# A change to a kernel

A Trainium2 kernel in raw Bass for eight cores. Each change is traced through the code before it is run; then its result is given, and at the end why.

## The inputs

The reference program's inputs, by name, type and shape, before any split over the cores:

~~~text
L0_attn_x: float32 [2, 1024, 128]
L0_attn_qkv_w: float32 [128, 384]
L0_attn_qkv_b: float32 [384]
L0_attn_w1w: float32 [128, 64]
L0_attn_w2w: float32 [128, 64]
L0_attn_r1w: float32 [128, 64]
L0_attn_r2w: float32 [128, 64]
L0_attn_memv_w: float32 [128, 128]
L0_attn_memv_b: float32 [128]
L0_attn_memg_w: float32 [128, 16]
L0_attn_memg_b: float32 [16]
L0_attn_mem_scale: float32 [16]
L0_attn_out_w: float32 [128, 128]
L0_attn_out_b: float32 [128]
L0_ffn_Wg: float32 [128, 8]
L0_ffn_W1: float32 [8, 128, 512]
L0_ffn_b1: float32 [8, 512]
L0_ffn_W2: float32 [8, 512, 128]
L0_ffn_b2: float32 [8, 128]
L1_attn_q_w: float32 [128, 128]
L1_attn_q_b: float32 [128]
L1_attn_k_w: float32 [128, 128]
L1_attn_k_b: float32 [128]
L1_attn_v_w: float32 [128, 128]
L1_attn_v_b: float32 [128]
L1_attn_o_w: float32 [128, 128]
L1_attn_o_b: float32 [128]
L1_ffn_ln1_g: float32 [128]
L1_ffn_ln1_b: float32 [128]
L1_ffn_Wqkv: float32 [128, 384]
L1_ffn_bqkv: float32 [384]
L1_ffn_Wo: float32 [128, 128]
L1_ffn_bo: float32 [128]
L1_ffn_ln2_g: float32 [128]
L1_ffn_ln2_b: float32 [128]
L1_ffn_gate_w: float32 [128, 8]
L1_ffn_W1: float32 [8, 128, 512]
L1_ffn_b1: float32 [8, 512]
L1_ffn_W2: float32 [8, 512, 128]
L1_ffn_b2: float32 [8, 128]
L1_ffn_rW1: float32 [128, 512]
L1_ffn_rb1: float32 [512]
L1_ffn_rW2: float32 [512, 128]
L1_ffn_rb2: float32 [128]
L1_ffn_coef_w: float32 [128, 2]
L1_ffn_coef_b: float32 [2]
~~~

## The kernel

This version passes the check below. Parts that the changes do not touch are left out, as marked.

~~~python
from contextlib import ExitStack
import numpy as np
import concourse.bass as bass
from concourse import mybir
ALU = mybir.AluOpType
ACT = mybir.ActivationFunctionType
AX_X = mybir.AxisListType.X
F32 = mybir.dt.float32
BF16 = mybir.dt.bfloat16
F32R = mybir.dt.float32r
P = 128
BATCH, SEQ, DIM = 2, 1024, 128
# ... lines 13 to 19 left out
EXPERTS, FFN = 8, 512
# ... lines 21 to 25 left out
ALL, OWN, QUARTER = range(NT), range(TB), range(TB, TB + QT)
# ... lines 27 to 36 left out
EPS = 1e-5
# ... lines 38 to 43 left out
WARM = 96
# ... lines 45 to 51 left out
VEC = {"f0_b1": 0, "f1_b1": 32, "rb1": 64, "a0_b": 68, "f1_b": 71, "ln1_g": 74, "ln1_b": 75, "ln2_g": 76,
       "ln2_b": 77, "a1_qb": 78, "a1_kb": 79}
# ... lines 54 to 58 left out
def quads(tiles):
    return [tiles[at:at + 4] for at in range(0, len(tiles), 4)]
def offsets(cols):
    out, at = {}, 0
# ... lines 63 to 73 left out
        self.kind = kind
# ... lines 75 to 77 left out
        self.normed = range(QUARTER.stop) if kind == "quarter" else self.key_tiles
        self.out_tiles = QUARTER if kind == "quarter" else self.key_tiles
# ... lines 80 to 121 left out
        last = self.jobs * self.H - 1
# ... lines 123 to 151 left out
        last = max(m for m, e in enumerate(events) if e[0] == "max")
# ... lines 153 to 165 left out
def build(nc, d, out):
    co, nconst = offsets(CONST_COLS)
    mo, nmask = offsets(MASK_COLS)
    CAUSAL, FULL, WINDOW, SHARE = (Mode(kind) for kind in ("causal", "full", "window", "quarter"))
    with ExitStack() as ctx:
        q_dram = nc.dram_tensor("q_stack_dram", (HEADS, ROWS, SEQ), BF16, kind="Internal").ap()
        k_dram = nc.dram_tensor("k_stack_dram", (HEADS, ROWS, PADDED), BF16, kind="Internal").ap()
        def sb(name, shape, dt=F32):
            return ctx.enter_context(nc.sbuf_tensor(name, shape, dt))
        def ps(name, shape):
            return ctx.enter_context(nc.psum_tensor(name, shape, F32))
        def sem(name):
            return ctx.enter_context(nc.semaphore(name))
        X = sb("X", [P, NT, DIM])
        LX = sb("LX", [P, NT, DIM])
        XN = sb("XN", [P, NT, DIM])
        XT = sb("XT", [P, BATCH, PADDED])
        stats = sb("stats", [P, NT, 6])
        mv = sb("mv", [P, NT, 2])
        spread = sb("spread", [P, NT, 2])
        rstd = sb("rstd", [P, NT, 2])
        const = sb("const", [P, nconst])
        nhalf = nmask - mo["later_key"][0]
# ... lines 189 to 192 left out
        halves = sb("halves", [P, 2, P + nhalf], BF16)
        vec_rows = sb("vec_rows", [P, P])
        vec = sb("vec", [P, P])
        b2_0 = sb("b2_0", [WARM, DIM])
        b2_1 = sb("b2_1", [WARM, DIM])
# ... lines 198 to 201 left out
        ident, identb = C("ident"), M("ident")
# ... lines 203 to 212 left out
        out_bias = sb("out_bias", [P, 3, DIM])
        mem_bias = sb("mem_bias", [P, MEM_W])
        a1_vb = sb("a1_vb", [P, DIM])
        vb_wide = sb("vb_wide", [P, 2, P])
        in_window = sb("in_window", [P, 2])
        gate_w = sb("gate_w", [P, EXPERTS + WARM])
        f0_gate, f1_gate = gate_w[:, 0:EXPERTS], gate_w[:, EXPERTS:2 * EXPERTS]
        coef_w = gate_w[:, 2 * EXPERTS:2 * EXPERTS + 2]
# ... lines 221 to 223 left out
        a1_raw = LX_all[:, 1536:2048].rearrange("p (a b) -> p a b", a=4)
        a1_w = sb("a1_w", [P, 4, DIM])
        W1 = [sb(f"W1_{k}", [P, FFN]) for k in range(2)]
        W2 = [sb(f"W2_{k}", [P, FC, DIM]) for k in range(2)]
# ... lines 228 to 234 stand in the diff
        pick2 = sb("pick2", [P, NT, EXPERTS])
# ... lines 236 to 240 left out
        coef = sb("coef", [P, EXPERTS + 1, NT])
        mem_tok = sb("mem_tok", [P, NT, MEM_W])
        memval = mem_tok[:, :, 0:DIM]
        memval_rows = mem_tok[0:WARM].rearrange("e t c -> e (t c)")
        coefT = memval_rows[0:EXPERTS + 1, :]
# ... lines 246 to 250 left out
        V = sb("V", [P, BATCH * HEADS, TB, DH])
# ... lines 252 to 259 left out
        ctx.enter_context(nc.sbuf_tensor("attention_or_experts", [P, 3 * NT * HEADS * LINE + NT * P], F32))
        VW = VW_all[:, 0:BATCH * HEADS * 2 * TB * DH].rearrange("p (b u d) -> p b u d", b=BATCH * HEADS, u=2 * TB)
# ... lines 262 to 272 left out
        negparts = sb("negparts", [P, 2 * PARTS * TB], BF16)
# ... lines 274 to 279 stand in the diff
        Lw, Lr, sq = (VW_all[:, k * n_line:(k + 1) * n_line].rearrange("p (t h c) -> p t h c", t=NT, h=HEADS)
# ... lines 281 to 299 left out
        pV, pU = ([pX[:, m * BLK:(m + 1) * BLK] for m in ms] for ms in (range(2), range(2, 6)))
# ... lines 301 to 307 stand in the diff
        vec_done = sem("vec_done")
        v_ready, v_free = sem("v_ready"), sem("v_free")
        s_ready, s_free = sem("s_ready"), sem("s_free")
        dve_step, pool_step = sem("dve_step"), sem("pool_step")
        var_ready, std_ready = sem("var_ready"), sem("std_ready")
        xn_ready, xt_ready = sem("xn_ready"), sem("xt_ready")
        gate_in, gate_exp = sem("gate_in"), sem("gate_exp")
        picks_ready, coef_ready, coefT_ready = sem("picks_ready"), sem("coef_ready"), sem("coefT_ready")
        w1_in, w2_in = ([sem(f"{name}_{k}") for k in range(2)] for name in ("w1_in", "w2_in"))
        h_ready, gelu_done = sem("h_ready"), sem("gelu_done")
        y_done, y_free = sem("y_done"), sem("y_free")
        bias1_ready = sem("bias1_ready")
# ... lines 320 to 336 left out
        bias_wide, out_bias_ready, biased = sem("bias_wide"), sem("out_bias_ready"), sem("biased")
# ... lines 338 to 346 left out
        LOADS = [
# ... lines 348 to 356 stand in the diff
            (vec_rows[68:71, :], d["L0_attn_qkv_b"].rearrange("(c p) -> c p", p=P)),
# ... lines 358 to 360 left out
            (vec_rows[76:77, :], d["L1_ffn_ln2_g"].unsqueeze(0)),
# ... lines 362 to 367 stand in the diff
            (out_bias[:, 1, :], rows_of("L1_ffn_bo", DIM)),
            (out_bias[:, 2, :], rows_of("L1_attn_o_b", DIM)),
# ... lines 370 to 387 left out
            (a1_raw[:, 0, :], d["L1_attn_q_w"]),
            (a1_raw[:, 1, :], d["L1_attn_k_w"]),
# ... lines 390 to 396 stand in the diff
            "full": dict(w=f1_qkv[:, :], wo=f1_out[:, :], qb=VEC["f1_b"], kb=VEC["f1_b"] + 1, ob=1),
            "window": dict(w=a1_w[:, 0:3, :].rearrange("p a b -> p (a b)"), wo=a1_w[:, 3, :], qb=VEC["a1_qb"],
# ... lines 399 to 404 stand in the diff
        def heads_of(t, mode):
# ... lines 406 to 410 left out
        def tiles_of(a, tiles):
            return a[:, tiles[0]:tiles[-1] + 1]
# ... lines 413 to 436 left out
        block = ctx.enter_context(nc.Block())
        @block.sync
        def _(sp):
            n = Count()
            for q, quad in enumerate(quads(ALL)):
                sp.dma_start(tiles_of(X, quad), tiles_of(x_tok, quad)).then_inc(x_loaded[q], 16)
# ... lines 443 to 454 stand in the diff
                    else:
                        first, second = d["L1_ffn_rW1"], d["L1_ffn_rW2"]
                    if n.w[k]:
                        sp.wait_ge(w1_split[k], n.w[k])
                    sp.dma_start(W1[k][:, :], first).then_inc(w1_in[k], 16)
                    if n.w[k]:
# ... lines 461 to 467 stand in the diff
                    if which:
                        return Kp, K_GROUPS, K_PART, KS, k_dram, b, PADDED
                    return Qp, Q_GROUPS, Q_PART, QS, q_dram, 1 if mode.kind == "quarter" else b, mode.QW
                def copy(j, which):
                    k = j % BUFFERS
                    parts, groups, _, dst, _, src, w = held(which, j)
# ... lines 474 to 513 left out
                for what, j, x in mode.schedule():
# ... lines 515 to 524 left out
                    elif what == "scores" and x == mode.H - 1 and j + BUFFERS < mode.jobs:
                        sp.wait_ge(st_ready, n.g + mode.H * (j + 1))
                        sp.wait_ge(parts_ready, n.parts + 2 * (2 * (j + BUFFERS) // HEADS) + 2)
# ... lines 528 to 531 left out
                for k in range(BUFFERS):
# ... lines 533 to 543 stand in the diff
                    stacks(arg)
                    experts(1, arg.out_tiles)
            sp.wait_ge(x_final, 1)
            sp.dma_start(out_tok, tiles_of(X, QUARTER)).then_inc(out_stored, 16)
            sp.wait_ge(out_stored, 16)
# ... lines 549 to 551 left out
            def link(ins):
                n.step += 1
                ins.then_inc(pool_step, 1)
                pool.wait_ge(pool_step, n.step)
# ... lines 556 to 651 left out
        def _(pe):
            n = Count()
            def v_bank():
                k = n.v
                n.v += 1
                pe.wait_ge(v_free, k + 1)
                return pV[k % 2]
            def s_bank():
                k = n.s
                n.s += 1
                pe.wait_ge(s_free, k + 1)
                return pO[k % 2][:, :]
            def turn4(src):
                bank = s_bank()
                for q, a in enumerate(src):
                    ins = pe.transpose(bank[:, q * P:(q + 1) * P], a, ident)
                ins.then_inc(s_ready, 1)
            def norm_turn(tiles):
                for quad in quads(tiles):
                    n.xn += 1
                    n.xt += 1
                    pe.wait_ge(xn_ready, n.xn)
# ... lines 674 to 688 stand in the diff
                    for which, pick in enumerate((pick1b, pick2b)):
                        bank = v_bank()
                        pe.matmul(bank[:, 0:len(tiles) * EXPERTS], M("before"),
                                  tiles_of(pick, tiles).rearrange("p t e -> p (t e)"),
                                  start=True, stop=False, skip_group_check=True)
# ... lines 694 to 704 left out
                        for m, (w, src, t, to) in enumerate(adds):
                            k = len(to)
                            ins = pe.matmul(bank[:, to[0] * EXPERTS:(to[-1] + 1) * EXPERTS].rearrange("p (t e) -> p t e", t=k),
# ... lines 708 to 730 stand in the diff
                    for m, (wp, xp) in enumerate(((0, 0), (0, 1), (1, 0))):
# ... lines 732 to 744 left out
            def first_up(tiles):
                pe.wait_ge(x_split, n.xs + 1)
                n.w[0] += 1
                pe.wait_ge(w1_split[0], n.w[0])
# ... lines 749 to 769 stand in the diff
                down(units[-1][0] % 2, n.u - 1, width)
                pe.wait_ge(y_free, n.u + 2)
            def project(mode):
# ... lines 773 to 813 left out
            def wide_bias():
                pe.wait_ge(bias_wide, 2)
                bank = v_bank()
                for m, wo in enumerate((a0_out, f1_out)):
                    ins = pe.matmul(bank[:, m * P:(m + 1) * P], vb_wide[:, m, :], wo[:, :], start=True, stop=True)
                ins.then_inc(v_ready, 1)
# ... lines 820 to 915 left out
            def attention(mode):
# ... lines 917 to 919 left out
                U, H = mode.U, mode.H
# ... lines 921 to 974 left out
            def out_proj(mode):
                a = ATTN_OF[mode.kind]
                if mode.kind == "causal":
                    pe.wait_ge(ao_ready, 1)
                for quad in quads(mode.out_tiles):
                    turn4([heads_of(t, mode).rearrange("p h d -> p (h d)") for t in quad])
                for quad in quads(mode.out_tiles):
                    n.aot += 1
                    pe.wait_ge(aot_ready, n.aot)
                    bank = v_bank()
# ... lines 985 to 1018 stand in the diff
            n = Count()
            act.sem_inc(s_free, 2)
            act.sem_inc(gelu_done, FC)
            act.wait_ge(first_loaded, 16 * FIRST)
            act.activation(masks[:, :], mask_in[:, :], ACT.Copy).then_inc(consts_done, 1)
            def s_take():
                k = n.s
# ... lines 1026 to 1038 stand in the diff
                        ins = act.activation(dst, bank, ACT.Copy)
                    else:
                        ins = act.activation(dst, bank, ACT.Identity, scale=vec[:, gb:gb + 1], bias=vec[:, gb + 1:gb + 2])
                    ins.then_inc(s_free, 1)
# ... lines 1043 to 1049 stand in the diff
                if layer:
# ... lines 1051 to 1067 stand in the diff
                    act.wait_ge(h_ready, FC * u + (c + 1))
# ... lines 1069 to 1085 stand in the diff
                a = ATTN_OF[mode.kind]
                for m, (which, b, at, width, _) in enumerate(mode.projections):
                    bias = a["kb"] if which else a["qb"]
                    act.wait_ge(v_ready, v0 + m + 1)
                    bank = pV[(v0 + m) % 2][:, 0:width]
                    act.activation(parts_of(which, b, at, width)[0], bank, ACT.Identity,
                                   bias=vec[:, bias:bias + 1]).then_inc(first_part, 1)
# ... lines 1093 to 1121 left out
            def attention(mode):
                H = mode.H
# ... lines 1124 to 1143 left out
            def out_proj(mode):
                for quad in quads(mode.out_tiles):
                    bank = s_take()
                    act.activation(AOT[:, quad[0] * P:(quad[-1] + 1) * P], bank[:, 0:len(quad) * P], ACT.Copy)\
                       .then_inc(s_free, 1)
                    act.wait_ge(s_free, n.s + 2)
                    act.sem_inc(aot_ready, 1)
            def memory():
                act.wait_ge(sig_in, 1)
                act.activation(gates[:, :, :], gates[:, :, :], ACT.Sigmoid).then_inc(sig_out, 1)
                for which in range(2):
                    act.wait_ge(norm_in, which + 1)
                    act.activation(norm[:, :, :], norm[:, :, :], ACT.Sqrt).then_inc(norm_out, 1)
# ... lines 1157 to 1179 stand in the diff
                    attention(arg)
                    if arg is CAUSAL:
# ... lines 1182 to 1188 stand in the diff
                    norm_turn(arg.out_tiles, VEC["ln2_g"])
                    gate(1, arg.out_tiles)
                    experts(1, arg.out_tiles)
        @block.vector
        def _(dve):
            n = Count()
            def link(ins):
                n.step += 1
                ins.then_inc(dve_step, 1)
                dve.wait_ge(dve_step, n.step)
            def v_take():
                k = n.v
# ... lines 1201 to 1233 stand in the diff
                found, rank = tiles_of(g[2], tiles), tiles_of(s1[:, 11], tiles)
                link(dve.tensor_reduce(m, src, AX_X, ALU.max))
                link(dve.tensor_tensor(found, src, bc(m, EXPERTS), ALU.is_equal))
                link(dve.tensor_tensor(found, found, C("rank").unsqueeze(1).broadcast_to([P, len(tiles), EXPERTS]), ALU.mult))
# ... lines 1238 to 1248 stand in the diff
                both = bank[:, 0:len(seen) * step].rearrange("p (t e) -> p t e", t=len(seen))
# ... lines 1250 to 1259 left out
                coefs = coef[:, 0:EXPERTS, tiles[0]:tiles[-1] + 1].rearrange("p e t -> p t e")
# ... lines 1261 to 1274 left out
                else:
# ... lines 1276 to 1290 left out
                    for which, (pick, w) in enumerate(((pick1, w1), (pick2, w2))):
                        bank = v_take()
                        kept = tiles_of(g[2 + which], tiles)
                        dve.scalar_tensor_tensor(kept.rearrange("p t e -> p (t e)"), bank[:, 0:len(tiles) * EXPERTS],
                                                 float(CAPACITY), tiles_of(pick, tiles).rearrange("p t e -> p (t e)"),
                                                 ALU.is_lt, ALU.mult).then_inc(v_free, 1)
# ... lines 1297 to 1308 stand in the diff
                for r, t in enumerate(block):
                    ins = dve.scalar_tensor_tensor(X[:, t, :], pO[u % 2][:, r * P:(r + 1) * P], coef[:, e, t:t + 1],
                                                   X[:, t, :], ALU.mult, ALU.add)
                ins.then_inc(y_free, 1)
# ... lines 1313 to 1321 stand in the diff
                    link(dve.tensor_copy(XS[0][:, b, 0:w], x))
                    dve.tensor_tensor(XS[1][:, b, 0:w], x, XS[0][:, b, 0:w].bitcast(F32), ALU.subtract).then_inc(x_split, 1)
            def split_w1(k):
# ... lines 1325 to 1329 left out
                dve.tensor_tensor(W1S[k][1][:, :], W1[k][:, :], W1S[k][0][:, :].bitcast(F32), ALU.subtract).then_inc(w1_split[k], 1)
# ... lines 1331 to 1341 stand in the diff
                    for b, block in enumerate(blocks):
# ... lines 1343 to 1345 left out
                        elif not single and b == len(blocks) // 4 and e < last:
# ... lines 1347 to 1352 stand in the diff
                    bank = v_take()[:, 0:width]
# ... lines 1354 to 1356 left out
                    bias = a["kb"] if which else a["qb"]
# ... lines 1358 to 1445 left out
            def out_proj(mode):
                n.jobs += 1
                dve.wait_ge(biased, n.jobs)
                for quad in quads(mode.out_tiles):
                    bank = v_take()[:, 0:len(quad) * P]
                    x4, lx4, x1 = (tiles_of(a, quad).rearrange("p t c -> p (t c)") for a in (X, LX, XN))
                    if mode.kind in ("full", "quarter"):
                        dve.tensor_tensor(x1, bank, lx4, ALU.add).then_inc(v_free, 1)
                        dve.wait_ge(v_free, n.v + 2)
                        link(dve.scalar_tensor_tensor(x4, x1, 0.5, x4, ALU.mult, ALU.add))
                    else:
                        dve.tensor_tensor(x4, bank, x4, ALU.add).then_inc(v_free, 1)
                dve.wait_ge(v_free, n.v + 2)
# ... lines 1459 to 1483 left out
            def memory_gate():
                dve.wait_ge(mem_taken, 3 * NT)
                dve.sem_inc(sig_in, 1)
                dve.wait_ge(sig_out, 2)
                link(dve.tensor_tensor(score_in[:, :, :], score_in[:, :, :], gates[:, :, :], ALU.mult))
                link(dve.tensor_reduce(gated[:, :], score_in[:, :, :], AX_X, ALU.add))
                link(dve.tensor_scalar(gated[:, :], gated[:, :], 1.0 / HEADS, None, ALU.mult))
            def add_memory():
                for t in range(NT):
                    a = heads_of(t, CAUSAL)
                    ins = dve.scalar_tensor_tensor(a, memval[:, t, :].rearrange("p (h d) -> p h d", h=HEADS),
                                                   gated[:, t:t + 1], a, ALU.mult, ALU.add)
                link(ins)
                dve.sem_inc(ao_ready, 1)
            def select_quarter():
                mine = tiles_of(X, QUARTER)
                for q in range(SHARES):
                    theirs = X[:, q * QT:(q + 1) * QT, :]
                    pick = C("quarter")[:, q:q + 1]
                    if q == 0:
                        link(dve.tensor_scalar(mine, theirs, pick, None, ALU.mult))
                    else:
                        link(dve.scalar_tensor_tensor(mine, theirs, pick, mine, ALU.mult, ALU.add))
            dve.sem_inc(v_free, 2)
            dve.sem_inc(y_free, 2)
            dve.sem_inc(y_done, 2)
# ... lines 1510 to 1554 stand in the diff
        'L0_attn_out_b', 'L0_ffn_Wg', 'L0_ffn_W1', 'L0_ffn_b1', 'L0_ffn_W2', 'L0_ffn_b2', 'L1_attn_q_w', 'L1_attn_q_b',
# ... lines 1556 to 1560 left out
    at = np.arange(P)
# ... lines 1562 to 1613 left out
~~~

## The check

Each version is built for the chip and then run in the instruction-level simulator with its race detector on. The run must end, and the outputs must be finite and agree with the reference within bounds. A version can fail by a data race, a semaphore race, a deadlock, NaN or inf, wrong values, a read of memory that it has not written, or a refusal by the build. The simulator fills memory that was never written with NaN and refuses most reads of bytes that still belong to an earlier tile. The race detector takes semaphore waits and drains, with what follows from them, as order. Queue order serves between TensorE's matmuls and transposes, except in the row-tile case below; on another engine it does not order a compute instruction's write after an earlier compute instruction's read, whatever the distance. It also counts as data races, when nothing orders them, two engines on one PSUM bank and 32-partition quadrant, reads included; two matmuls from different row tiles of one tiling mode into one bank and quadrant; and two Pool instructions in which different Q7 cores both read or both write the same 16 partitions, the cores being counted from each operand's start partition. A wait on an engine's compute instruction covers its earlier compute instructions. Most reads of SBUF or PSUM bytes last written under another tensor's name are refused, padding included.

## Change 1, to the kernel above

~~~diff
--- before.py
+++ after.py
@@ -228,7 +228,6 @@
         bias1 = [sb(f"bias1_{k}", [P, FC]) for k in range(2)]
         hidden_all = sb("hidden", [P, 2, FC, BLK])
         hidden = [hidden_all[:, k] for k in range(2)]
-        halves_in = hidden_all[:, 0].rearrange("p c b -> p (c b)")[:, 0:2 * (P + nhalf)].rearrange("p (s f) -> p s f", s=2)
         logits = sb("logits", [P, NT, EXPERTS])
         g = [sb(f"gate_{k}", [P, NT, EXPERTS]) for k in range(4)]
         pick1 = sb("pick1", [P, NT, EXPERTS])
@@ -274,6 +273,7 @@
         max_rows = [sb(f"max_rows_{k}", [2 * PARTS * TB, P], BF16) for k in range(2)]
         rden = [sb(f"rden_{k}", [P, TB, 2]) for k in range(2)]
         AO = sb("AO", [P, TB, BATCH * HEADS, DH])
+        halves_in = AO[:, :, :, :].rearrange("p t h d -> p (t h d)")[:, 0:2 * (P + nhalf)].rearrange("p (s f) -> p s f", s=2)
         pts = hidden_all[:, :, :, :].rearrange("p k c b -> p (k c b)")\
             .rearrange("p (t g h c) -> p t g h c", t=NT, g=4, h=HEADS)
         n_line = NT * HEADS * LINE
@@ -301,7 +301,8 @@
         pP = [pX[:, 2 * m * BLK:2 * (m + 1) * BLK].rearrange("p (h f) -> p h f", h=2) for m in range(RING)]
         pO = [ps(f"pO_{k}", [P, BLK]) for k in range(2)]
         first_loaded = sem("first_loaded")
-        loaded = sem("loaded")
+        loaded, vec_loaded = sem("loaded"), sem("vec_loaded")
+        halves_done, a1_done = sem("halves_done"), sem("a1_done")
         x_loaded = [sem(f"x_loaded_{q}") for q in range(len(quads(ALL)))]
         set_up = sem("set_up")
         consts_done = sem("consts_done")
@@ -348,9 +349,6 @@
             (const[:, :], d["consts"][:, 0:nconst]),
             (mask_in[:, :], d["mask_consts"][:, 0:nmask]),
             (f0_gate, d["L0_ffn_Wg"]),
-            (f1_gate, d["L1_ffn_gate_w"]),
-            (coef_w, d["L1_ffn_coef_w"]),
-            (b2_0[0:EXPERTS, :], d["L0_ffn_b2"]),
             (vec_rows[0:32, :], d["L0_ffn_b1"].rearrange("e (c p) -> (e c) p", p=P)),
             (vec_rows[32:64, :], d["L1_ffn_b1"].rearrange("e (c p) -> (e c) p", p=P)),
             (vec_rows[64:68, :], d["L1_ffn_rb1"].rearrange("(c p) -> c p", p=P)),
@@ -362,6 +360,9 @@
             (vec_rows[77:78, :], d["L1_ffn_ln2_b"].unsqueeze(0)),
             (vec_rows[78:79, :], d["L1_attn_q_b"].unsqueeze(0)),
             (vec_rows[79:80, :], d["L1_attn_k_b"].unsqueeze(0)),
+            (f1_gate, d["L1_ffn_gate_w"]),
+            (coef_w, d["L1_ffn_coef_w"]),
+            (b2_0[0:EXPERTS, :], d["L0_ffn_b2"]),
             (b2_1[0:EXPERTS, :], d["L1_ffn_b2"]),
             (b2_1[EXPERTS:EXPERTS + 1, :], d["L1_ffn_rb2"].unsqueeze(0)),
             (out_bias[:, 0, :], rows_of("L0_attn_out_b", DIM)),
@@ -390,7 +391,7 @@
             (a1_raw[:, 2, :], d["L1_attn_v_w"]),
             (a1_raw[:, 3, :], d["L1_attn_o_w"]),
         ]
-        FIRST = 6
+        FIRST, VECTORS = 3, 14
         PLAN = [("moe", ALL), ("attn", CAUSAL), ("moe", OWN), ("l1", FULL), ("attn", WINDOW), ("l1", SHARE)]
         ATTN_OF = {
             "causal": dict(w=a0_qk[:, :], wo=a0_out[:, :], qb=VEC["a0_b"], kb=VEC["a0_b"] + 1, ob=0),
@@ -399,6 +400,15 @@
                            kb=VEC["a1_kb"], ob=2),
         }
         ATTN_OF["quarter"] = ATTN_OF["full"]
+        def SIDE(layer, tiles):
+            blocks = quads(tiles)
+            at = len(blocks)
+            out = {}
+            for q, quad in enumerate(blocks):
+                out[at + 2 * q], out[at + 2 * q + 1] = ("coefs", quad), ("b2", quad)
+            if tiles is ALL:
+                out[at + 2 * len(blocks)], out[at + 2 * len(blocks) + 2] = "a1", "bias"
+            return out
         def tile_cols(t, shift=0):
             at = WIN + t % TB * P + shift
             return XT[:, t // TB, at:at + P]
@@ -443,12 +453,13 @@
             sp.wait_ge(set_up, 1)
             for dst, src in LOADS[:FIRST]:
                 sp.dma_start(dst, src).then_inc(first_loaded, 16)
-            for dst, src in LOADS[FIRST:]:
-                sp.dma_start(dst, src).then_inc(loaded, 16)
-            def experts(layer, tiles):
+            for dst, src in LOADS[FIRST:VECTORS]:
+                sp.dma_start(dst, src).then_inc(vec_loaded, 16)
+            def experts(layer, tiles, since=0, until=None):
                 w1, w2 = d[f"L{layer}_ffn_W1"], d[f"L{layer}_ffn_W2"]
                 nblk = len(quads(tiles))
-                for e in range(EXPERTS + layer):
+                last = EXPERTS + layer if until is None else until
+                for e in range(since, last):
                     k = e % 2
                     if e < EXPERTS:
                         first, second = w1[e], w2[e]
@@ -461,7 +472,8 @@
                         sp.wait_ge(y_done, n.u + 2 + nblk * max(e - 1, 0))
                     sp.dma_start(W2[k][:, :, :], second.rearrange("(c p) o -> p c o", p=P)).then_inc(w2_in[k], 16)
                     n.w[k] += 1
-                n.u += nblk * (EXPERTS + layer)
+                if last == EXPERTS + layer:
+                    n.u += nblk * last
             def stacks(mode):
                 def held(which, j):
                     b = 2 * j // HEADS
@@ -533,11 +545,14 @@
                     sp.wait_ge(stack_in[k], 16 * n.loads[k])
                 for k in range(2):
                     sp.wait_ge(rows_in[k], 16 * n.rows[k])
+            experts(0, ALL, 0, 2)
+            for dst, src in LOADS[VECTORS:]:
+                sp.dma_start(dst, src).then_inc(loaded, 16)
             for kind, arg in PLAN:
                 if kind == "moe":
                     if arg is OWN:
                         sp.wait_ge(mem_taken, 3 * NT)
-                    experts(0, arg)
+                    experts(0, arg, 0 if arg is OWN else 2)
                 elif kind == "attn":
                     stacks(arg)
                 else:
@@ -674,15 +689,21 @@
                     turn4([XN[:, t, :] for t in quad])
             def wait_xt():
                 pe.wait_ge(xt_ready, n.xt)
-            def gate(layer, seen, tiles):
-                wait_xt()
+            def norm_gate(layer, seen, tiles):
                 bank = v_bank()
                 step, at = (LOGITS1, EXPERTS) if layer else (EXPERTS, 0)
-                for i, t in enumerate(seen):
-                    ins = pe.matmul(bank[:, i * step:i * step + WARM], tile_cols(t), gate_w[:, at:at + WARM], start=True, stop=True)
+                before, all_quads = n.xt, quads(seen)
+                for q in range(len(all_quads) + 1):
+                    if q < len(all_quads):
+                        norm_turn(all_quads[q])
+                    if q:
+                        pe.wait_ge(xt_ready, before + q)
+                        for t in all_quads[q - 1]:
+                            i = t - seen[0]
+                            ins = pe.matmul(bank[:, i * step:(i + 1) * step], tile_cols(t), gate_w[:, at:at + step],
+                                            start=True, stop=True, skip_group_check=True)
                 ins.then_inc(v_ready, 1)
-                if n.u:
-                    first_up(tiles)
+                first_up(tiles)
                 if not layer:
                     pe.wait_ge(picks_ready, n.picks + 1)
                     n.picks += 1
@@ -708,23 +729,20 @@
                                             w, src[:, t, :].unsqueeze(1).broadcast_to([P, k, EXPERTS]),
                                             start=False, stop=(m == len(adds) - 1), skip_group_check=True)
                         ins.then_inc(v_ready, 1)
-                ne = EXPERTS + (1 if layer else 0)
-                pe.wait_ge(coef_ready, n.coef + 1)
-                n.coef += 1
-                for quad in quads(tiles):
-                    bank = s_bank()
-                    for r, t in enumerate(quad):
-                        ins = pe.matmul(bank[0:ne, r * P:(r + 1) * P], coef[:, 0:ne, t], ident, start=True, stop=True)
-                    ins.then_inc(s_ready, 1)
-                b2 = b2_1 if layer else b2_0
-                for quad in quads(tiles):
-                    n.coefT += 1
-                    pe.wait_ge(coefT_ready, n.coefT)
-                    bank = v_bank()
-                    for r, t in enumerate(quad):
-                        ins = pe.matmul(bank[:, r * P:(r + 1) * P], memval_rows[:, t * P:(t + 1) * P], b2[:, :],
-                                        start=True, stop=True)
-                    ins.then_inc(v_ready, 1)
+            def turn_coefs(layer, quad):
+                ne = EXPERTS + layer
+                bank = v_bank()
+                for r, t in enumerate(quad):
+                    ins = pe.matmul(bank[0:ne, r * P:(r + 1) * P], coef[:, 0:ne, t], ident, start=True, stop=True)
+                ins.then_inc(v_ready, 1)
+            def add_b2(layer, quad):
+                n.coefT += 1
+                pe.wait_ge(coefT_ready, n.coefT)
+                bank = v_bank()
+                for r, t in enumerate(quad):
+                    ins = pe.matmul(bank[:, r * P:(r + 1) * P], memval_rows[:, t * P:(t + 1) * P], (b2_1 if layer else b2_0)[:, :],
+                                    start=True, stop=True)
+                ins.then_inc(v_ready, 1)
             def up(k, u, blk, w):
                 for c in range(FC):
                     pe.wait_ge(gelu_done, FC * u + (c + 1))
@@ -749,21 +767,36 @@
                 up(0, n.u, 0, len(quads(tiles)[0]) * P)
             def experts(layer, tiles):
                 pe.wait_ge(s_free, n.s + 2)
-                blocks, begun = quads(tiles), n.u > 0
+                blocks = quads(tiles)
                 units = [(e, b) for e in range(EXPERTS + layer) for b in range(len(blocks))]
                 width = len(blocks[0]) * P
                 for m, (e, b) in enumerate(units):
-                    if m or not begun:
+                    if m:
                         if e == 0:
                             pe.wait_ge(x_split, n.xs + b + 1)
                         if b == 0:
                             n.w[e % 2] += 1
                             pe.wait_ge(w1_split[e % 2], n.w[e % 2])
                         up(e % 2, n.u + m, b, width)
-                    if m:
                         k, first = units[m - 1][0] % 2, units[m - 1][1] == 0
                         n.w2[k] += first
                         down(k, n.u + m - 1, width)
+                    side = SIDE(layer, tiles).get(m)
+                    if side == "a1":
+                        turn_a1()
+                    elif side == "bias":
+                        wide_bias()
+                    elif side:
+                        what, quad = side
+                        if what == "coefs":
+                            if quad == blocks[0]:
+                                n.coef += 1
+                                pe.wait_ge(coef_ready, n.coef)
+                                if n.u == 0:
+                                    pe.wait_ge(loaded, 16 * len(LOADS[VECTORS:]))
+                            turn_coefs(layer, quad)
+                        else:
+                            add_b2(layer, quad)
                 n.u += len(units)
                 n.xs += len(blocks)
                 n.w2[units[-1][0] % 2] += len(blocks) == 1
@@ -985,34 +1018,34 @@
                     for r, t in enumerate(quad):
                         ins = pe.matmul(bank[:, r * P:(r + 1) * P], AOT[:, t * P:(t + 1) * P], a["wo"], start=True, stop=True)
                     ins.then_inc(v_ready, 1)
-            def turn_weights():
-                pe.wait_ge(loaded, 16 * len(LOADS[FIRST:]))
+            def turn_vectors():
+                pe.wait_ge(vec_loaded, 16 * (VECTORS - FIRST))
                 bank = s_bank()
                 pe.transpose(bank[:, 0:P], vec_rows[:, :], ident).then_inc(s_ready, 1)
-                turn4([a1_raw[:, q, :] for q in range(4)])
-                pe.wait_ge(vec_done, 2)
+            def turn_a1():
+                bank = v_bank()
+                for q in range(4):
+                    ins = pe.transpose(bank[:, q * P:(q + 1) * P], a1_raw[:, q, :], ident)
+                ins.then_inc(v_ready, 1)
             pe.wait_ge(first_loaded, 16 * FIRST)
             pe.wait_ge(set_up, 2)
             pe.wait_ge(consts_done, 1)
+            turn_vectors()
             for kind, arg in PLAN:
+                if kind == "moe":
+                    norm_gate(0, ALL, arg)
+                    experts(0, arg)
+                    continue
+                norm_turn(arg.normed)
                 if arg is CAUSAL:
-                    wide_bias()
-                norm_turn(ALL if kind == "moe" else arg.normed)
-                if kind == "moe":
-                    gate(0, ALL, arg)
-                    if n.u == 0:
-                        turn_weights()
-                    experts(0, arg)
-                elif kind == "attn":
-                    project(arg)
-                    attention(arg)
-                    out_proj(arg)
-                else:
-                    project(arg)
-                    attention(arg)
-                    out_proj(arg)
-                    norm_turn(arg.out_tiles)
-                    gate(1, arg.out_tiles, arg.out_tiles)
+                    pe.wait_ge(halves_done, 1)
+                elif arg is WINDOW:
+                    pe.wait_ge(a1_done, 1)
+                project(arg)
+                attention(arg)
+                out_proj(arg)
+                if kind == "l1":
+                    norm_gate(1, arg.out_tiles, arg.out_tiles)
                     experts(1, arg.out_tiles)
         @block.scalar
         def _(act):
@@ -1026,13 +1059,19 @@
                 n.s += 1
                 act.wait_ge(s_ready, k + 1)
                 return pO[k % 2][:, :]
-            def norm_turn(tiles, gb=None, twice=False):
-                for quad in quads(tiles):
+            def norm_turn(tiles, gb=None, twice=False, with_experts=False):
+                def root(quad):
                     n.var += 1
                     act.wait_ge(var_ready, n.var)
                     held = tiles_of(spread, quad)[:, :, 0:1 + twice]
                     act.activation(held, held, ACT.Sqrt).then_inc(std_ready, 1)
-                for quad in quads(tiles):
+                all_quads = quads(tiles)
+                ahead = len(all_quads) if with_experts else 1
+                for quad in all_quads[:ahead]:
+                    root(quad)
+                for q, quad in enumerate(all_quads):
+                    if ahead <= q + 1 < len(all_quads):
+                        root(all_quads[q + 1])
                     bank = s_take()[:, 0:len(quad) * P]
                     dst = cols_of(quad)
                     if gb is None:
@@ -1043,7 +1082,6 @@
                     act.wait_ge(s_free, n.s + 2)
                     act.sem_inc(xt_ready, 1)
             def gate(layer, tiles):
-                ne = EXPERTS + (1 if layer else 0)
                 n.gate += 1
                 act.wait_ge(gate_in, n.gate)
                 act.activation(tiles_of(g[1], tiles), tiles_of(g[0], tiles), ACT.Exp).then_inc(gate_exp, 1)
@@ -1051,17 +1089,10 @@
                     n.gate += 1
                     act.wait_ge(gate_in, n.gate)
                     act.activation(tiles_of(coefe, tiles), tiles_of(coef2, tiles), ACT.Exp).then_inc(gate_exp, 1)
-                if n.u:
-                    act.preload_act_table(ACT.Gelu)
-                    n.bias1 += 1
-                    act.wait_ge(bias1_ready, n.bias1)
-                    gelus(n.u, len(quads(tiles)[0]) * P, 0)
-                for quad in quads(tiles):
-                    bank = s_take()
-                    act.activation(coefT[0:ne, quad[0] * P:(quad[-1] + 1) * P], bank[0:ne, 0:len(quad) * P], ACT.Copy)\
-                       .then_inc(s_free, 1)
-                    act.wait_ge(s_free, n.s + 2)
-                    act.sem_inc(coefT_ready, 1)
+                act.preload_act_table(ACT.Gelu)
+                n.bias1 += 1
+                act.wait_ge(bias1_ready, n.bias1)
+                gelus(n.u, len(quads(tiles)[0]) * P, 0)
             def gelus(u, w, k):
                 act.wait_ge(y_done, u + 1)
                 for c in range(FC):
@@ -1069,17 +1100,17 @@
                     act.activation(hidden[u % 2][:, c, 0:w], pU[c][:, 0:w], ACT.Gelu,
                                    bias=bias1[k][:, c:c + 1]).then_inc(gelu_done, 1)
             def experts(layer, tiles):
-                begun = n.u > 0
-                if not begun:
-                    act.preload_act_table(ACT.Gelu)
                 for e in range(EXPERTS + layer):
-                    if e or not begun:
+                    if e:
                         n.bias1 += 1
                         act.wait_ge(bias1_ready, n.bias1)
                     for b, block in enumerate(quads(tiles)):
-                        if e or b or not begun:
+                        if e or b:
                             gelus(n.u, len(block) * P, e % 2)
                         n.u += 1
+                        if n.u == 2 * len(quads(ALL)):
+                            act.wait_ge(loaded, 16 * len(LOADS[VECTORS:]))
+                            act.activation(halves[:, :, :], halves_in, ACT.Copy).then_inc(halves_done, 1)
             def project(mode):
                 v0 = projection_items[n.projections]
                 n.projections += 1
@@ -1157,23 +1188,17 @@
             def memory_gate():
                 act.wait_ge(sig_in, 2)
                 act.activation(score_in[:, :, :], score_in[:, :, :], ACT.Sigmoid).then_inc(sig_out, 1)
-            def turn_weights():
-                bank = s_take()
-                act.activation(vec[:, :], bank[:, 0:P], ACT.Copy).then_inc(s_free, 1)
-                bank = s_take()
-                act.activation(halves[:, :, :], halves_in, ACT.Copy)
-                act.activation(a1_w[:, :, :].rearrange("p a b -> p (a b)"), bank[:, :], ACT.Copy).then_inc(s_free, 1)
-                act.wait_ge(s_free, n.s + 2)
-                act.sem_inc(vec_done, 2)
+            bank = s_take()
+            act.activation(vec[:, :], bank[:, 0:P], ACT.Copy).then_inc(s_free, 1)
+            act.wait_ge(s_free, n.s + 2)
+            act.sem_inc(vec_done, 1)
             for kind, arg in PLAN:
                 if kind == "moe":
                     norm_turn(ALL)
                     gate(0, arg)
-                    if n.u == 0:
-                        turn_weights()
                     experts(0, arg)
                 elif kind == "attn":
-                    norm_turn(arg.normed)
+                    norm_turn(arg.normed, with_experts=True)
                     project(arg)
                     if arg is CAUSAL:
                         memory()
@@ -1182,7 +1207,7 @@
                         memory_gate()
                     out_proj(arg)
                 else:
-                    norm_turn(arg.normed, VEC["ln1_g"], True)
+                    norm_turn(arg.normed, VEC["ln1_g"], True, arg is FULL)
                     project(arg)
                     attention(arg)
                     out_proj(arg)
@@ -1201,33 +1226,33 @@
                 n.v += 1
                 dve.wait_ge(v_ready, k + 1)
                 return pV[k % 2]
+            def spreads(src, quad, twice):
+                for t in quad:
+                    ins = dve.bn_stats(stats[:, t, :], src[:, t, :])
+                link(ins)
+                for t in quad:
+                    ins = dve.bn_aggr(mv[:, t, :], stats[:, t, :])
+                link(ins)
+                var, held = tiles_of(mv, quad)[:, :, 1], tiles_of(spread, quad)
+                if twice:
+                    dve.tensor_scalar(held[:, :, 1], var, 1.0 + EPS, EPS * EPS, ALU.mult, ALU.add)
+                dve.tensor_scalar(held[:, :, 0], var, EPS, None, ALU.add).then_inc(var_ready, 1)
+            def normed(src, dst, quad, twice):
+                n.std += 1
+                dve.wait_ge(std_ready, n.std)
+                link(dve.reciprocal(tiles_of(rstd, quad)[:, :, 0:1 + twice], tiles_of(spread, quad)[:, :, 0:1 + twice]))
+                for t in quad:
+                    ins = dve.tensor_scalar(dst[:, t, :], src[:, t, :], mv[:, t, 0:1], rstd[:, t, twice:twice + 1],
+                                            ALU.subtract, ALU.mult)
+                ins.then_inc(xn_ready, 1)
             def layer_norm(src, dst, tiles, twice=False):
-                def spreads(quad):
-                    for t in quad:
-                        if n.u == 0 and t == quad[0]:
-                            dve.wait_ge(x_loaded[t // 4], 16)
-                        ins = dve.bn_stats(stats[:, t, :], src[:, t, :])
-                    link(ins)
-                    for t in quad:
-                        ins = dve.bn_aggr(mv[:, t, :], stats[:, t, :])
-                    link(ins)
-                    var, held = tiles_of(mv, quad)[:, :, 1], tiles_of(spread, quad)
-                    if twice:
-                        dve.tensor_scalar(held[:, :, 1], var, 1.0 + EPS, EPS * EPS, ALU.mult, ALU.add)
-                    dve.tensor_scalar(held[:, :, 0], var, EPS, None, ALU.add).then_inc(var_ready, 1)
-                def normed(quad):
-                    n.std += 1
-                    dve.wait_ge(std_ready, n.std)
-                    link(dve.reciprocal(tiles_of(rstd, quad)[:, :, 0:1 + twice], tiles_of(spread, quad)[:, :, 0:1 + twice]))
-                    for t in quad:
-                        ins = dve.tensor_scalar(dst[:, t, :], src[:, t, :], mv[:, t, 0:1], rstd[:, t, twice:twice + 1],
-                                                ALU.subtract, ALU.mult)
-                    ins.then_inc(xn_ready, 1)
                 for m, quad in enumerate(quads(tiles)):
-                    spreads(quad)
+                    if n.u == 0:
+                        dve.wait_ge(x_loaded[m], 16)
+                    spreads(src, quad, twice)
                     if m:
-                        normed(quads(tiles)[m - 1])
-                normed(quads(tiles)[-1])
+                        normed(src, dst, quads(tiles)[m - 1], twice)
+                normed(src, dst, quads(tiles)[-1], twice)
             def bc(ap, k):
                 return ap.unsqueeze(2).broadcast_to([P, ap.shape[1], k])
             def pick_largest(src, dst, m, tiles):
@@ -1238,11 +1263,13 @@
                 link(dve.tensor_reduce(rank, found, AX_X, ALU.max))
                 link(dve.tensor_tensor(dst, found, bc(rank, EXPERTS), ALU.is_equal))
             def gate(layer, seen, tiles):
-                if n.u:
-                    split_tokens(tiles, 0, 1)
-                    prepare(layer, 0)
                 if n.u == 0:
                     dve.wait_ge(first_loaded, 16 * FIRST)
+                    dve.wait_ge(vec_done, 1)
+                ahead = min(2, len(quads(tiles)))
+                split_tokens(tiles, 0, 1)
+                prepare(layer, 0)
+                split_tokens(tiles, 1, ahead)
                 bank = v_take()
                 m1, m2, z, rz, e2, g2, den, rden2, w1, w2 = (tiles_of(s1[:, q], seen) for q in range(10))
                 step = LOGITS1 if layer else EXPERTS
@@ -1297,12 +1324,35 @@
                         dve.wait_ge(v_free, n.v + 2)
                         link(dve.tensor_tensor(kept, kept, bc(w[:, 0:len(tiles)], EXPERTS), ALU.mult))
                     dve.tensor_tensor(coefs, tiles_of(g[2], tiles), tiles_of(g[3], tiles), ALU.add).then_inc(coef_ready, 1)
-                split_tokens(tiles, 1 if n.u else 0, len(quads(tiles)))
-                for quad in quads(tiles):
-                    bank = v_take()
-                    x4 = tiles_of(X, quad).rearrange("p t c -> p (t c)")
-                    dve.tensor_tensor(x4, bank[:, 0:len(quad) * P], x4, ALU.add).then_inc(v_free, 1)
+                split_tokens(tiles, ahead, len(quads(tiles)))
+                n.xt += len(quads(seen))
+            def take_coefs(layer, quad):
+                ne = EXPERTS + layer
+                bank = v_take()
+                dve.tensor_copy(coefT[0:ne, quad[0] * P:(quad[-1] + 1) * P], bank[0:ne, 0:len(quad) * P]).then_inc(v_free, 1)
                 dve.wait_ge(v_free, n.v + 2)
+                dve.sem_inc(coefT_ready, 1)
+            def take_b2(quad):
+                bank = v_take()
+                x4 = tiles_of(X, quad).rearrange("p t c -> p (t c)")
+                dve.wait_ge(y_free, n.u + 2)
+                dve.tensor_tensor(x4, bank[:, 0:len(quad) * P], x4, ALU.add).then_inc(v_free, 1)
+                dve.wait_ge(v_free, n.v + 2)
+            def take_a1():
+                bank = v_take()
+                dve.tensor_copy(a1_w[:, :, :].rearrange("p a b -> p (a b)"), bank[:, :]).then_inc(v_free, 1)
+                dve.wait_ge(v_free, n.v + 2)
+                dve.sem_inc(a1_done, 1)
+                dve.wait_ge(set_up, 3)
+                for m, which in enumerate(("a0_b", "f1_b")):
+                    at = VEC[which] + 2
+                    dve.tensor_scalar(vb_wide[:, m, :], ident, 0.0, vec[:, at:at + 1], ALU.mult, ALU.add).then_inc(bias_wide, 1)
+            def take_bias_rows():
+                bank = v_take()
+                biases = out_bias[:, 0:2, :].rearrange("p m c -> p (m c)")
+                dve.tensor_tensor(biases, bank[:, 0:2 * DIM], biases, ALU.add).then_inc(v_free, 1)
+                dve.wait_ge(v_free, n.v + 2)
+                dve.sem_inc(out_bias_ready, 1)
             def add_unit(u, block, e):
                 dve.wait_ge(y_done, u + 3)
                 dve.wait_ge(y_free, u + 2)
@@ -1313,9 +1363,8 @@
             def take_bias(k, at):
                 dve.tensor_scalar(bias1[k][:, :], vec[:, at:at + FC], 1.0, None, ALU.mult).then_inc(bias1_ready, 1)
             def split_tokens(tiles, first, stop):
-                if first == 0:
-                    n.xt += len(quads(tiles))
-                    dve.wait_ge(xt_ready, n.xt)
+                if stop > first:
+                    dve.wait_ge(xt_ready, n.xt + stop)
                 for b in range(first, stop):
                     block = quads(tiles)[b]
                     x, w = cols_of(block), len(block) * P
@@ -1331,11 +1380,10 @@
             def prepare(layer, e):
                 take_bias(e % 2, VEC["f1_b1" if layer else "f0_b1"] + FC * e)
                 split_w1(e % 2)
-            def experts(layer, tiles):
+            def experts(layer, tiles, twice=None):
                 blocks, last = quads(tiles), EXPERTS + layer - 1
                 single = len(blocks) == 1
-                if n.u == 0:
-                    prepare(layer, 0)
+                side = SIDE(layer, tiles)
                 if single:
                     prepare(layer, 1)
                 for e in range(last + 1):
@@ -1347,6 +1395,23 @@
                             prepare(layer, e + 1)
                         add_unit(n.u, block, e)
                         n.u += 1
+                        now = side.get(e * len(blocks) + b + 1)
+                        if now == "a1":
+                            take_a1()
+                        elif now == "bias":
+                            take_bias_rows()
+                        elif now and now[0] == "coefs":
+                            take_coefs(layer, now[1])
+                        elif now:
+                            take_b2(now[1])
+                        if e == last and twice is not None:
+                            dve.wait_ge(y_free, n.u + 2)
+                            spreads(X, block, twice)
+                            if b == len(blocks) - 2:
+                                for quad in blocks[:-1]:
+                                    normed(X, XN, quad, twice)
+                if twice is not None:
+                    normed(X, XN, blocks[-1], twice)
                 dve.wait_ge(y_free, n.u + 2)
             def project(mode):
                 for which, b, at, width, last in mode.projections:
@@ -1510,45 +1575,29 @@
             dve.sem_inc(o_free, 2)
             for kind, arg in PLAN:
                 if kind == "moe":
+                    if arg is ALL:
+                        layer_norm(X, XN, ALL)
+                    gate(0, ALL, arg)
+                    experts(0, arg, arg is OWN)
+                    continue
+                if arg is SHARE:
+                    select_quarter()
+                    layer_norm(X, XN, arg.normed, True)
+                n.xt += len(quads(arg.normed))
+                project(arg)
+                if arg is CAUSAL:
+                    memory()
+                attention(arg)
+                if arg is CAUSAL:
+                    memory_gate()
+                    add_memory()
+                out_proj(arg)
+                if arg is CAUSAL:
                     layer_norm(X, XN, ALL)
-                    n.xt += len(quads(ALL)) - len(quads(arg))
-                    gate(0, ALL, arg)
-                    if n.u == 0:
-                        dve.wait_ge(vec_done, 2)
-                        dve.wait_ge(set_up, 3)
-                        for m, which in enumerate(("a0_b", "f1_b")):
-                            at = VEC[which] + 2
-                            dve.tensor_scalar(vb_wide[:, m, :], ident, 0.0, vec[:, at:at + 1], ALU.mult, ALU.add)\
-                               .then_inc(bias_wide, 1)
-                    experts(0, arg)
-                elif kind == "attn":
-                    if arg is CAUSAL:
-                        bank = v_take()
-                        biases = out_bias[:, 0:2, :].rearrange("p m c -> p (m c)")
-                        dve.tensor_tensor(biases, bank[:, 0:2 * DIM], biases, ALU.add).then_inc(v_free, 1)
-                        dve.wait_ge(v_free, n.v + 2)
-                        dve.sem_inc(out_bias_ready, 1)
-                    layer_norm(X, XN, arg.normed)
-                    n.xt += len(quads(arg.normed))
-                    project(arg)
-                    if arg is CAUSAL:
-                        memory()
-                    attention(arg)
-                    if arg is CAUSAL:
-                        memory_gate()
-                        add_memory()
-                    out_proj(arg)
-                else:
-                    if arg is SHARE:
-                        select_quarter()
-                    layer_norm(X, XN, arg.normed, True)
-                    n.xt += len(quads(arg.normed))
-                    project(arg)
-                    attention(arg)
-                    out_proj(arg)
+                elif kind == "l1":
                     layer_norm(XN, XN, arg.out_tiles)
                     gate(1, arg.out_tiles, arg.out_tiles)
-                    experts(1, arg.out_tiles)
+                    experts(1, arg.out_tiles, None if arg is SHARE else False)
             dve.sem_inc(x_final, 1)
 _INS = ['L0_attn_x', 'L0_attn_qkv_w', 'L0_attn_qkv_b', 'L0_attn_w1w', 'L0_attn_w2w', 'L0_attn_r1w', 'L0_attn_r2w',
         'L0_attn_memv_w', 'L0_attn_memv_b', 'L0_attn_memg_w', 'L0_attn_memg_b', 'L0_attn_mem_scale', 'L0_attn_out_w',
~~~

### Trace

1. Hunks in order.
- `halves_in` moves from `hidden_all` to `AO`.
- Semaphores `vec_loaded`, `halves_done` and `a1_done` are added. `LOADS` is reordered, and `FIRST, VECTORS = 3, 14`.
- `SIDE` maps a unit number to side work.
- SP issues the weights of experts 0 and 1 before the last loads.
- PE: `norm_gate` interleaves transposes and logits. Coefficient turns, b2 sums, a1 turns and wide bias go into the unit loop on `pV`, and `first_up` is now unconditional.
- ACT: roots are interleaved or taken ahead, `halves` is copied when `n.u == 8`, and `vec_done` rises by 1.
- DVE: `spreads`/`normed` are split out. New are `take_coefs`, `take_b2`, `take_a1`, `take_bias_rows` and a norm inside the last expert. `split_tokens` gets new counts.

2. Load counts. Entries: const, mask, `f0_gate` make 3. Vector rows are 0:32, 32:64, 64:68, 68:71, three left-out lines for 71 to 75, then 76, 77, 78, 79. That is 11, so 14 in all. `vec_loaded` reaches 176, and PE waits `16 * (VECTORS - FIRST)` = 176. The remaining loads use `loaded` with `len(LOADS[VECTORS:])` on both sides. `f1_gate` moved past `VECTORS`, and the layer 0 logits read only `gate_w[:, 0:8]`, which `first_loaded` covers.

3. Does SP stall before those last loads? `experts(0, ALL, 0, 2)` has `n.w[k]` equal to 0 for both k, so neither guarded wait is issued. With `last` = 2, not 8, `n.u` stays 0. The second call runs e = 2..7 and adds 4*8 = 32 once. For OWN, since = 0 and `n.w` is nonzero, as before.

4. `halves_in` in AO. AO has TB * BATCH*HEADS * DH = 8*2*128 = 2048 columns, and hidden[0] also had FC*BLK = 2048, so the slice fits. ACT reads it after `act.wait_ge(loaded, ...)`. AO is rewritten by attention after later ACT increments that PE and DVE have waited for. The move is needed because the first Gelu now writes `hidden[0]` inside `gate`. PE reads `halves` only after `halves_done`. `n.u` passes 8 = 2*4 once, in the first moe.

5. Start-up order. PE `turn_vectors` takes s item 0, and ACT's first `s_take` is the vec copy. It then waits `s_free` 3 and raises `vec_done` to 1. DVE waits 1 before `prepare` reads `vec`. Quad transposes are s items 1 to 4; item 2 needs `s_free` 3, given by the vector copy. ACT runs root0, root1, take0, root2. DVE runs spreads0, spreads1, normed0, spreads2, normed1. Root1 needs only spreads1 and take0 needs normed0, so no cycle forms.

6. `norm_gate` trips, four quads. q=0 turns quad 0. q=1 turns quad 1, then waits `before + 1` and makes the logits of tiles 0-3. q=4 only makes the logits of tiles 12-15. Each start clears bits, not data, as the Trainium skill's PSUM page states, and no group accumulates, so earlier columns survive. For the quarter, `i = t - seen[0]` gives 0 and 1.

7. `first_up` at n.u = 0 needs `x_split` 1 and `w1_split[0]` 1. DVE issues both before `v_take`. `split_tokens(tiles, 1, 2)` waits `xt_ready` 2, and PE reaches all turns without needing a split. `up` waits `gelu_done` 1..4, given by the initial FC. ACT finishes the gate exponentials, then waits `bias1_ready`, already given. `n.xt` rises by `len(quads(seen))` once per gate, and attention adds its own count, matching PE.

8. Unit loop for ALL. SIDE is 4,5 / 6,7 / 8,9 / 10,11, then 12 a1 and 14 bias. PE does side m after `down(m-1)`; DVE does `side.get(index + 1)` after adding unit index = m-1. The V item order therefore agrees. At m=4 PE issues down(3), so DVE adds unit 3 and takes coefs; at m=5 PE waits `coefT_ready`, given by that take. At m=12 DVE gives `bias_wide` 2, and PE waits for it at m=14. For SHARE, coefs falls at 1 and b2 at 2 of nine units, with one block each.

9. Does DVE read `coef` in the first `add_unit` with its own write unordered? PE now waits `coef_ready` only at m=len(blocks), which is 4 for ALL, so `y_done` no longer carries it, and the Trainium skill's VectorE page says DRAIN does not make a read after write safe. For ALL, `split_tokens(tiles, 2, 4)` follows the write and its `link(dve.tensor_copy(XS[0]...` waits on a later DVE instruction, which covers it. For two blocks that split is empty, but `b == len(blocks) // 4` is b == 0, so `prepare(layer, 1)` runs before `add_unit`. For one block `prepare(layer, 1)` precedes the loop. `split_w1` ends by reading `W1S[k][0]`; the lines that write it are left out. A wait or an explicit drain there is needed for that subtract.

10. X in `take_b2`. `add_unit` raises `y_free` and n.u grows by one, so `dve.wait_ge(y_free, n.u + 2)` is exactly the last add. The v_free wait then closes the b2 write before the next unit. `take_coefs` writes `mem_tok` rows 0 to ne-1. In OWN, `add_memory` read those bytes under `link`, and that link is waited. Between quads the columns are disjoint.

11. Norm in the last expert. ALL: b=0,1,2 spread; at b=2 `normed` of quads 0..2 runs; b=3 spreads, then normed 3. ACT root 0 comes after its last gelus, which depend on PE but not on this DVE wait. Root 3 needs spreads 3, after std 1..3, so roots in order progress. With two blocks, b=0 is both spread and normed. `arg is OWN` gives twice=True, matching ACT's True for FULL; FULL passes False for WINDOW. SHARE keeps `layer_norm` on both sides. XN is free, since DVE took the logits made after its transposes.

12. Banks and new operands. Down products stay in `pO` after `pe.wait_ge(s_free, n.s + 2)`, and side work uses `pV`, disjoint from `pU` = blocks 2..5. Each new DVE copy has one PSUM input and an fp32 SBUF output. `a1_raw` is read after PE's `loaded` wait at m=4, and `a1_w` is read after `a1_done`.

13. Added V items shift `v0 = projection_items[n.projections]` on ACT. Its definition is left out. If PE records it while emitting, it follows the new count; the printed lines do not settle it. Pool's waits for `out_bias_ready` and `xn_ready` are also left out. Its X update previously had to stay behind the norm reads too, since the release came before `layer_norm`.

14. No printed line yields a fault. The riskiest new access is the first `add_unit` reading `coef`, closed by the links in `split_tokens` and, less visibly, by `prepare`. The remaining doubt is the unseen Pool and `projection_items` lines. The forecast is a pass.

Verdict before the run: it passes the check (chance of passing: 73 in 100).

### Result

The version passed the check. It also gave the right result on a Trainium2 chip.

## Why change 1 passed

A near version deadlocked:

~~~text
DeadlockException: Deadlock detected!
simulate(): machine quiescent with 23 timeline(s) still parked — deadlock:
  core 0 I-11606: parked on SemWait { wait: SyncWait { sync_type: semaphore, id: 114, ant_name: Some("s_ready"), wait_mode: sem_ge_imm, wait_value: Some(6), wait_reg: None }, receive_overhead_ns: 8 }
  core 0 I-137: parked on SemWait { wait: SyncWait { sync_type: semaphore, id: 141, ant_name: Some("parts_ready"), wait_mode: sem_ge_imm, wait_value: Some(1), wait_reg: None }, receive_overhead_ns: 0 }
[cut]
~~~

From that version to this one:

~~~diff
--- before.py
+++ after.py
@@ -1060,5 +1060,5 @@
                 act.wait_ge(s_ready, k + 1)
                 return pO[k % 2][:, :]
-            def norm_turn(tiles, gb=None, twice=False):
+            def norm_turn(tiles, gb=None, twice=False, with_experts=False):
                 def root(quad):
                     n.var += 1
@@ -1067,7 +1067,9 @@
                     act.activation(held, held, ACT.Sqrt).then_inc(std_ready, 1)
                 all_quads = quads(tiles)
-                root(all_quads[0])
+                ahead = len(all_quads) if with_experts else 1
+                for quad in all_quads[:ahead]:
+                    root(quad)
                 for q, quad in enumerate(all_quads):
-                    if q + 1 < len(all_quads):
+                    if ahead <= q + 1 < len(all_quads):
                         root(all_quads[q + 1])
                     bank = s_take()[:, 0:len(quad) * P]
@@ -1197,5 +1199,5 @@
                     experts(0, arg)
                 elif kind == "attn":
-                    norm_turn(arg.normed)
+                    norm_turn(arg.normed, with_experts=True)
                     project(arg)
                     if arg is CAUSAL:
@@ -1206,5 +1208,5 @@
                     out_proj(arg)
                 else:
-                    norm_turn(arg.normed, VEC["ln1_g"], True)
+                    norm_turn(arg.normed, VEC["ln1_g"], True, arg is FULL)
                     project(arg)
                     attention(arg)
~~~

The easiest place to break is the norm moved into the last expert. On ALL, DVE at `b == len(blocks) - 2` (b = 2) runs `normed` for quads 0, 1 and 2 before it adds the last unit. The third needs three `std_ready` counts.

In the near version ACT issued roots 0 and 1, then waited in `s_take` for the transposes of quad 0. PE makes those only after `pe.wait_ge(y_free, n.u + 2)`, so after DVE has added the last unit. DVE stood in `normed` of quad 2, waiting for root 2, which ACT would issue only after that bank. The cycle is ACT to PE to DVE to ACT.

The message fits: `s_ready` 6 is the next bank after one vector bank and four quads of the first moe, so the first transpose of the causal norm. The message does not print the DVE wait; that part is read from the code. The `parts_ready` wait likely is a consequence.

Now `ahead = len(all_quads) if with_experts else 1` puts all roots before the first `s_take`. Root 3 needs the last spreads, which need roots 0 to 2 and no transpose. With two blocks only quad 0 is normed early. SHARE keeps one root ahead, matching `layer_norm`. The rule is the code's own: blocking waits in one engine's stream hold all that follows them.

The trace in hindsight. Step 11 decided it: it ran b = 0 to 3, placed `normed` of quads 0 to 2 before the last spreads, and found that "roots in order progress". It did not name the PE wait on `y_free` before the transposes, nor say that `ahead` is what keeps root 2 in front of the first `s_take`. Step 14 then ranked the `coef` read as riskiest instead. Step 9 rested partly on left-out lines of `split_w1`, and step 13 on the unseen Pool code and `projection_items`. The pass settles these doubts for the checked run; the right result on the chip is separate evidence.

To carry over. When a norm moves into the tail of an earlier phase, count how many square roots the Vector engine needs before its last add, and check that the Scalar engine issues that many before its first wait on a transpose that depends on that add.
